# A change to a kernel

A Trainium2 kernel in raw Bass. Each change is traced through the code before it is run; then its result is given, and at the end why.

## The inputs

The reference program's inputs, by name, type and shape:

~~~text
x: float32 [4, 512, 512]
ctx_1024: float32 [4, 512, 256]
L0_attn_w_atten: float32 [1536, 512]
L0_attn_w_proj: float32 [512, 512]
L0_xattn_Wq: float32 [128, 256]
L0_xattn_bq: float32 [128]
L0_xattn_Wk: float32 [128, 256]
L0_xattn_bk: float32 [128]
L0_ffn_W_router: float32 [512, 8]
L0_ffn_We_gate: float32 [8, 512, 352]
L0_ffn_We_up: float32 [8, 512, 352]
L0_ffn_We_down: float32 [8, 352, 512]
L0_ffn_Ws_gate: float32 [512, 704]
L0_ffn_Ws_up: float32 [512, 704]
L0_ffn_Ws_down: float32 [704, 512]
~~~

## The kernel

This version passes the check below. Parts that the changes do not touch are left out, as marked.

~~~python
from contextlib import ExitStack
import numpy as np
import concourse.bass as bass
from concourse import mybir
P = 128
F32 = mybir.dt.float32
F32R = mybir.dt.float32r
I32 = mybir.dt.int32
ALU = mybir.AluOpType
ACT = mybir.ActivationFunctionType
AX_X = mybir.AxisListType.X
BATCHES, TOKENS, DIM = 4, 512, 512
CTX = 256
HEADS, HDIM = 16, 32
EXPERTS, EDIM = 8, 352
SHARED = 2
SLOTS = EXPERTS + SHARED
TT = TOKENS // P
TILES = BATCHES * TT
CC = DIM // P
GROUPS = HEADS * HDIM // P
GH = P // HDIM
STEPS = GROUPS * TT
# ... lines 24 to 27 left out
SLOT_COLS = ROUTED_TILES + 2
GU_SIZE, D_SIZE = SLOTS * 2 * DIM * EDIM, SLOTS * EDIM * DIM
EXP_LAG, INVERT_LAG, TURN_LAG, WEIGH_LAG = 1, 2, 3, 4
HCHUNKS = [(f * P, min(P, EDIM - f * P)) for f in range((EDIM + P - 1) // P)]
NF = len(HCHUNKS)
# ... lines 33 to 35 left out
LOWEST = -3e38
PLACES = STEPS * GH
FFN_PLACE = BATCHES * PLACES + 4
QUERIES, KEYS = (-1, -1, 1, 1), (3, 5, 7, 7)
# ... lines 40 to 46 stand in the diff
SAME_VALUE_COPIES = (13, 16, 24, 26)
# ... lines 48 to 61 stand in the diff
    energy=(12, 13, 15, 16), energy_max=(12, 13, 15, 16), energy_exp=(14, 15, 16, 21), energy_divide=(15, 18, 21, 25),
    attention_turn=(32, 34, 34, 35), attention_copy=(33, 34, 35, 35),
    second_stats=(23, 31, 31, 32), second_variance=(33,), second_scale=(36, 37, 40, 41), second_turn=(40, 41, 42, 43),
# ... lines 65 to 71 stand in the diff
    project=((16, 16, 17, 17), (18, 18, 19, 19), (20, 20, 21, 21), (22, 22, 23, 23)), add_projected=(18, 20, 22, 24),
    second_stats=(19, 21, 23, 25), second_variance=(26,), attention_turn=(25, 26, 27, 27), attention_copy=(25, 26, 27, 28),
# ... lines 74 to 80 stand in the diff
            return stack.enter_context(nc.sbuf_tensor(name, shape, dt))
        def sem(name):
            return stack.enter_context(nc.semaphore(name))
        def under(name, shape, dt=F32):
            with ExitStack() as at:
                return at.enter_context(nc.sbuf_tensor(name, shape, dt))
        with ExitStack() as low:
            xnT_low = low.enter_context(nc.sbuf_tensor("xnT_low", [P, CC, TOKENS], F32R))
            wqk_high = [low.enter_context(nc.sbuf_tensor(f"wqk_high{g}", [P, CC, 2 * P], F32R)) for g in range(GROUPS)]
        acc = sb("acc", [P, TILES, DIM])
        ident = sb("ident", [P, P])
# ... lines 92 to 100 left out
        def sb(name, shape, dt=F32):
            return attention.enter_context(nc.sbuf_tensor(name, shape, dt))
# ... lines 103 to 108 left out
        assert (2 + CC + 4) * TOKENS >= 2 * CC * EDIM + NF * DIM
        def stack_slot(slot):
            return [sb(f"{name}{slot}", [3 * HDIM, GH, TOKENS], F32R) for name in ("qs", "ks")]
        def group_weights(g):
            raw = under(f"wqk{g}", [P, CC, 2 * P])
# ... lines 114 to 140 left out
        bias_sb = sb("bias_sb", [P, 2])
# ... lines 142 to 160 left out
        silu_unused = sb("silu_unused", [P, 1])
# ... lines 162 to 171 left out
        RES = (BATCHES - 1) * TT
        def weight_pieces():
            values = [tuple(w[:, c:c + 2, :] for w in (wv_sb, wv_high, wv_low)) for c in (0, 2)]
            groups = [(wqk[g][:], wqk_high[g][:], wqk_low[g][:]) for g in range(GROUPS)]
            return [groups[0]] + values + groups[1:]
# ... lines 177 to 187 left out
        def sb(name, shape, dt=F32):
            return stack.enter_context(nc.sbuf_tensor(name, shape, dt))
        gu_raw = sb("gu_raw", [P, 2 * CC, EDIM])
        d_raw = sb("d_raw", [P, NF, DIM])
        gu_hi, d_hi, gu_lo, d_lo = [], [], [], []
# ... lines 193 to 198 left out
        class Path:
            def __init__(self, name, xT_bank, buffers):
# ... lines 201 to 211 left out
                self.h_done = sem(name + "_h_done")
                self.hT_mm = sem(name + "_hT_mm")
# ... lines 214 to 216 left out
                self.y_out = sem(name + "_y_out")
        G_BANK, U_BANK, HT_BANK, Y_BANK, COUNT_BANK = 0, 1, 5, 3, 7
        shared = Path("shared", None, 2)
        sg = sb("sg", [P, EDIM])
        hidden = sb("hidden", [P, NF * P])
        h_hi = sb("h_hi", [P, NF, P], F32R)
        h_lo = sb("h_lo", [P, NF, P], F32R)
# ... lines 224 to 236 left out
        both = sb("both", [P, TILES, EXPERTS])
        tots = sb("tots", [P, TILES, EXPERTS])
        before = sb("before", [P, TILES + 1, EXPERTS])
# ... lines 240 to 252 left out
        ps = stack.enter_context(nc.psum_tensor("ps", [P, 8, 512], F32))
        S_BANK, T_BANK, O_BANK, QK_BANK, X_BANK = 0, 2, 4, 5, 6
        HALVES = (slice(0, TOKENS // 2), slice(TOKENS // 2, TOKENS))
# ... lines 256 to 265 left out
        def unit(G, i, half=0):
            return 2 * G + i + 2 if G else 2 * half + i
# ... lines 268 to 274 left out
                return X_BANK + t % 2
            return X_BANK if t % 2 == (b == 1) else QK_BANK
        def first_norm_places(b):
# ... lines 278 to 288 stand in the diff
        TABLE_PLACES = (36, 36, 37, 37, 38, 38, 39, 39)
        LAG, STORE_LAG = 2, 5
        def shared_step(place):
# ... lines 292 to 300 left out
        def group_start(G):
            b, g = divmod(G, GROUPS)
            return b * PLACES + (g - 1) * STEPS if g else (b - 1) * PLACES
        def units_at(place, early_at, first_at, at):
            return [(G, i) for G in range(1, ALL_GROUPS)
                    for i, when in enumerate(early_at[G] if G in early_at else at if G % GROUPS else first_at)
                    if group_start(G) + when == place]
        def chunks_at(place, start, at):
            return [c for c in range(CC) if max(0, start + at[c]) == place]
        def tiles_at(place, start, at):
            return [t for t, when in enumerate(at) if start + when == place]
        def cross_at(place):
            for p in range(BATCHES):
                since = place - (p + 1) * PLACES
# ... lines 315 to 322 left out
        w_high = sem("w_high")
        w_split = sem("w_split")
# ... lines 325 to 333 left out
        v_mm = sem("v_mm")
        v_done = sem("v_done")
        qk_mm = sem("qk_mm")
# ... lines 337 to 394 left out
        y_stored = sem("y_stored")
        y_all = sem("y_all")
        y_cleared = sem("y_cleared")
# ... lines 398 to 403 stand in the diff
        W_LOADS = 5
        STACK = 2 * 3 * 16
        ROUTER_LINKS = 20
        def weight_chunks(gu, d):
            return ([gu[:, i:i + 2, :] for i in range(0, 2 * CC, 2)] +
                    [d[:, 0:NF - 1, :], d[0:HCHUNKS[-1][1], NF - 1, :]])
# ... lines 410 to 416 left out
        out_v = out.rearrange("(t p) d -> p t d", p=P)
# ... lines 418 to 424 left out
        def _(sp):
            def stack_high(G, i, half=0, cols=slice(0, TOKENS), done=stacked):
                sp.wait_ge(rope_high, unit(G, i, half) + 1)
                for j in ((0, 1), (0, 2))[i]:
                    sp.dma_start(stacks[G % 2][i][j * HDIM:(j + 1) * HDIM, :, cols].bitcast(F32),
                                 rope_b[i][:, cols]).then_inc(done, 16)
            def stack_low(G, i, half=0, cols=slice(0, TOKENS), done=stacked):
                j = (2, 1)[i]
                sp.wait_ge(rope_done, unit(G, i, half) + 1)
                sp.dma_start(stacks[G % 2][i][j * HDIM:(j + 1) * HDIM, :, cols].bitcast(F32),
                             rope_a[i][:, cols]).then_inc(done, 16)
# ... lines 436 to 444 left out
            def load_residual(p):
# ... lines 446 to 448 left out
                sp.dma_start(acc[:, RES:RES + TT, :], x_v[p]).then_inc(residual_loaded, 16)
# ... lines 450 to 453 left out
            def store_mixed(p):
                sp.wait_ge(xm_added, p * TT + TT)
                sp.dma_start(mixed_v[:, p * TT:(p + 1) * TT, :], acc[:, RES:RES + TT, :]).then_inc(mixed_stored, 16)
# ... lines 457 to 465 left out
            def load_weights(s):
                if not isinstance(s, int) or s:
                    sp.wait_ge(lo_made, s * WC)
                f0, fn = HCHUNKS[-1]
# ... lines 470 to 472 left out
                sp.dma_start(d_raw[0:fn, NF - 1, :], d_v[bass.ds(s * EDIM + f0, fn), :]).then_inc(raw_loaded, 16)
# ... lines 474 to 503 left out
            for place in range(FFN_PLACE):
# ... lines 505 to 516 left out
                b, at = divmod(place, PLACES)
# ... lines 518 to 526 left out
                if place == LOAD_ACC:
                    sp.wait_ge(qk_mm, unit(ALL_GROUPS - 1, 1) + 1)
                    sp.wait_ge(v_mm, TILES)
                    sp.wait_ge(mixed_stored, 16 * (BATCHES - 2))
                    sp.dma_start(acc[:, 0:2 * TT, :], mixed_v[:, 0:2 * TT, :]).then_inc(acc_loaded, 16)
# ... lines 532 to 547 left out
            sp.dma_start(acc[:, 2 * TT:RES, :], mixed_v[:, 2 * TT:RES, :]).then_inc(acc_loaded, 16)
# ... lines 549 to 560 left out
            def store_tiles(e):
                lo, hi = block_range(sp, e)
                with sp.Fori(lo, hi) as j:
                    sp.wait_ge(routed.y_out, j + 2)
# ... lines 565 to 578 left out
            sp.nop().then_inc(y_all, 1)
            for j in range(TILES + 3, 2 * TILES + STORE_LAG):
                if j < 2 * TILES:
                    load_tokens(j)
# ... lines 583 to 592 stand in the diff
            nc.gpsimd.memset(ident[:], 0.0).then_inc(zeroed, 1)
            nc.gpsimd.memset(power[:], -0.5).then_inc(zeroed, 1)
            pool.wait_ge(zeroed, 3)
            nc.gpsimd.affine_select(out=ident[:], in_=ident[:], compare_op=ALU.not_equal, fill=1.0, base=0,
# ... lines 597 to 610 left out
            def times_sine(G, i, half=0, cols=slice(0, TOKENS)):
                low = rope_a[i][:, cols]
                pool.wait_ge(rope_raw, 2 * unit(G, i, half) + 1)
                nc.gpsimd.tensor_tensor(low, low, sin_sb[:, cols], ALU.mult).then_inc(rope_sine, 1)
            def low_of_sum(G, i, half=0, cols=slice(0, TOKENS)):
# ... lines 616 to 621 stand in the diff
                        root(norm2, p)
                    if since in when["third_variance"]:
                        root(norm3, p)
            first_root(0)
            first_root(1)
            pool.wait_ge(tables_loaded, 32)
            for half in range(2):
                times_sine(0, 0, half, HALVES[half])
                times_sine(0, 1, half, HALVES[half])
                low_of_sum(0, 0, half, HALVES[half])
                low_of_sum(0, 1, half, HALVES[half])
            for place in range(FFN_PLACE):
                for G, i in units_at(place, OWN_RAW, FIRST_ROPE_RAW, ROPE_RAW):
                    times_sine(G, i)
                for G, i in units_at(place, OWN_SUM, FIRST_ROPE_SUM, ROPE_SUM):
# ... lines 637 to 642 stand in the diff
            pool.wait_ge(r_link, BATCHES * ROUTER_LINKS)
            pool.wait_ge(xn3_stored, 16 * BATCHES)
            nc.gpsimd.iota(lanes[:], pattern=[[1, P]], base=0, channel_multiplier=0,
                           allow_small_or_imprecise_dtypes=True).then_inc(consts_b, 1)
# ... lines 647 to 696 left out
        def _(act):
            def copy_turned(norm, k, t, dst, bank):
                act.wait_ge(norm.turned, k * TT + t + 1)
                nc.scalar.copy(dst, ps[:, bank, :].rearrange("p (c n) -> p c n", c=CC)).then_inc(norm.copied, 1)
# ... lines 701 to 703 left out
            pieces = weight_pieces()
            def weight_high(k):
                raw, high, low = pieces[k]
                nc.scalar.copy(high, raw).then_inc(w_high, 1)
# ... lines 708 to 714 left out
            def copy_probsT(n, h):
# ... lines 716 to 719 left out
                nc.scalar.copy(probsT[n % 2][:, h, 0:w], ps[:, T_BANK + h % 2, 0:w]).then_inc(pT_done, 1)
# ... lines 721 to 727 left out
            def copy_values(b, t, bank):
                act.wait_ge(v_mm, b * TT + t + 1)
                if b == 2:
                    act.wait_ge(pv_mm, b * STEPS)
                nc.scalar.copy(value_tile(b, t), ps[:, bank, :].rearrange("p (g n) -> p g n", g=GROUPS)).then_inc(v_done, 1)
            def cross(place):
                for p, since, when in cross_at(place):
                    for i in tiles_at(since, 0, when["context_copy"]):
                        act.wait_ge(qk2_mm, 2 * p + 2)
                        nc.scalar.activation(ctx_sb[:, i, :], ps[:, X_BANK + 1 - i, :], ACT.Identity,
                                             bias=bias_sb[:, i:i + 1], scale=1.0).then_inc(qk2_done, 1)
                    for t in tiles_at(since, 0, when["energy_exp"]):
# ... lines 740 to 745 left out
                        nc.scalar.activation(xn[:, t, :], ps[:, X_BANK + t % 2, :], ACT.Exp, bias=a_nb[:, t:t + 1],
                                             scale=1.0, accum_out=a_sums[:, t:t + 1]).then_inc(e_exp, 1)
                    for t in tiles_at(since, 0, when["attention_copy"]):
                        act.wait_ge(aT_mm, p * TT + t + 1)
                        act.wait_ge(proj_mm, p * TT + TT)
                        nc.scalar.copy(attT[:, :, t * P:(t + 1) * P],
# ... lines 752 to 758 left out
                    for t in tiles_at(since, 0, when["third_copy"]):
                        copy_turned(norm3, p, t, xn_xT[:, t, :, :], X_BANK + t % 2)
                    if since in when["router_copy"]:
                        act.wait_ge(r_mm, p + 1)
# ... lines 763 to 769 stand in the diff
                src, dst = weight_chunks(gu_raw, d_raw)[i], weight_chunks(gu_hi[buf], d_hi[buf])[i]
                nc.scalar.copy(dst, src).then_inc(hi_made, 1)
            def attend(place):
# ... lines 773 to 784 left out
                for b in range(BATCHES):
                    for t in tiles_at(place, b * PLACES, value_places(b)[1]):
                        copy_values(b, t, QK_BANK if b else FIRST_VALUE_BANKS[t])
                for b in range(1, BATCHES):
                    for t in tiles_at(place, (b - 1) * PLACES, first_norm_places(b)["copy"]):
                        copy_first_turned(b, t)
                for k, at in enumerate(SPLIT_WEIGHTS):
                    if place == at:
                        weight_high(k)
                cross(place)
                if place in SPLIT_PLACES:
                    if place == SPLIT_PLACES[0]:
                        act.wait_ge(raw_loaded, RAW)
                        act.wait_ge(s_mm, (ALL_STEPS - TT) * GH)
                    high_part(0, 0, SPLIT_PLACES.index(place))
            def split(n, buf, parts):
                for i in parts:
                    high_part(n, buf, i)
            def turn(path, j):
# ... lines 804 to 810 left out
                nc.scalar.copy(path.xT_hi[buf][:], source.rearrange("p (c n) -> p c n", c=CC)).then_inc(path.xT_hi_done, 1)
            def silu(path, j):
                act.wait_ge(path.gu_mm, j + 1)
                nc.scalar.activation(sg[:], ps[:, G_BANK, 0:EDIM], ACT.Silu).then_inc(path.sg_done, 1)
            def hidden_high(path, j):
                act.wait_ge(path.hT_mm, j + 1)
                nc.scalar.copy(h_hi[:], ps[:, HT_BANK, 0:NF * P].rearrange("p (f n) -> p f n", f=NF))\
                    .then_inc(path.h_hi_done, 1)
            def put_routed(j):
                act.wait_ge(routed.y_mm, j + 1)
                act.wait_ge(y_stored, j * 16 + 16)
                nc.scalar.copy(y_sb[:], ps[:, Y_BANK, :]).then_inc(routed.y_out, 1)
            def stack_first_keys(half, done):
                cols = HALVES[half]
                act.wait_ge(rope_high, unit(0, 1, half) + 1)
                for j in (0, 2):
                    act.dma_start(stacks[0][1][j * HDIM:(j + 1) * HDIM, :, cols].bitcast(F32), rope_b[1][:, cols])\
                        .then_inc(done, 16)
                act.wait_ge(rope_done, unit(0, 1, half) + 1)
                act.dma_start(stacks[0][1][HDIM:2 * HDIM, :, cols].bitcast(F32), rope_a[1][:, cols]).then_inc(done, 16)
            for t in range(TT):
                copy_first_turned(0, t)
            for half, done in enumerate((stacked_first, stacked)):
# ... lines 834 to 836 left out
            turn(shared, 0)
            for place in range(SHARED_PLACES):
                for half in range(2):
                    attend(FFN_PLACE + 2 * place + half)
# ... lines 841 to 854 stand in the diff
                    high_part(1, 1, place - NEXT_SPLIT)
            hidden_high(shared, TILES - 1)
            act.wait_ge(slots_ready, 2)
            for e in range(EXPERTS):
                lo, hi = block_range(act, e)
# ... lines 860 to 868 stand in the diff
                if e == 0:
                    act.wait_ge(shared.y_mm, TILES)
                split(e + 2, e % 2, range(CC, WC))
                with act.Fori(lo + 1, hi) as j:
                    silu(routed, j)
                    turn(routed, j + 1)
                    put_routed(j - 1)
                    hidden_high(routed, j)
            for j in range(TILES, 2 * TILES):
                if j + 1 < 2 * TILES:
                    turn(shared, j + 1)
                silu(shared, j)
# ... lines 881 to 887 stand in the diff
            for _ in range(WARM):
                nc.tensor.matmul(ps[:, S_BANK, 0:P], mask[:, 0:P], mask[:, 0:P], start=True, stop=True)
            pe.wait_ge(consts, 3)
            def turn_tile(norm, k, t, bank):
                pe.wait_ge(norm.scaled, k * TT + t + 1)
                for c in range(CC):
                    part = xn_xT[:, t, c, :] if norm is norm1 else xn[:, t, c * P:(c + 1) * P]
                    last = nc.tensor.transpose(ps[:, bank, c * P:(c + 1) * P], part, ident[:])
                last.then_inc(norm.turned, 1)
            def turn_first(b, t):
                if t < 2:
                    if b == 1 or t == 1:
                        pe.wait_ge(rope_raw, 2 * unit(GROUPS * b - 1, t if b == 1 else 1) + 2)
# ... lines 901 to 922 left out
            def project_qk(G, i, chunks, bank, cols=slice(0, TOKENS)):
                b, g = divmod(G, GROUPS)
                if 0 in chunks and G:
                    if i:
                        before = (G - 1, 1) if bank == X_BANK else (0, 1) if bank == O_BANK else (G, 0)
                        pe.wait_ge(rope_raw, 2 * unit(*before) + 2)
                    elif g == 0:
                        pe.wait_ge(xnT_low_done, (b - 1) * TT + TT)
                    elif G == 1:
                        pe.wait_ge(rope_raw, 2 * unit(0, 0) + 2)
                    elif b == 2 and g == 1:
                        pe.wait_ge(rope_raw, 2 * unit(G - 1, 1) + 2)
                    else:
                        pe.wait_ge(v_done, b * TT + ((0, 2, 4) if b == 2 else (1, 3, 4))[g - 1])
                        if b == 0:
                            pe.wait_ge(rope_raw, 2 * unit(G - 1, 0) + 2)
                if 0 in chunks and b:
                    pe.wait_ge(w_split, WEIGHTS_SPLIT[g])
                at = slice(i * P, (i + 1) * P)
                high, low = wqk_high[g], wqk_low[g]
                products = ((high, xnT_high), (high, xnT_low), (low, xnT_high)) if b else ((wqk[g], xnT),)
                for c in chunks:
                    for k, (w, xT) in enumerate(products):
                        last = nc.tensor.matmul(ps[:, bank, cols], w[:, c, at], xT[:, c, cols],
                                                start=(c == 0 and k == 0), stop=(c == CC - 1 and k == len(products) - 1))
                if CC - 1 in chunks:
                    last.then_inc(qk_mm, 1)
            def values(b, t, chunks, bank=QK_BANK):
                if 0 in chunks:
# ... lines 952 to 954 left out
                    elif t == 0:
                        pe.wait_ge(rope_raw, 2 * unit(GROUPS * b + (b == 2), 1) + 2)
                        pe.wait_ge(w_split, 3)
                    elif b == 2 and t != 2:
                        pe.wait_ge(v_done, b * TT + t)
                    elif t == 1:
                        pe.wait_ge(rope_raw, 2 * unit(GROUPS * b + 1, 1) + 2)
                    elif t == 2 and b != 2:
                        pe.wait_ge(v_done, b * TT + 2)
                    else:
                        pe.wait_ge(rope_raw, 2 * unit(GROUPS * b + 2, 1) + 2)
# ... lines 966 to 970 left out
                if CC - 1 in chunks:
                    v.then_inc(v_mm, 1)
# ... lines 973 to 984 left out
            def turn_probs(n, h):
# ... lines 986 to 992 left out
                for j in range(n % TT + 1):
                    last = nc.tensor.transpose(ps[:, T_BANK + h % 2, j * P:(j + 1) * P],
                                               probs[n % TT][:, h, j * P:(j + 1) * P], ident[:])
                last.then_inc(pT_mm, 1)
# ... lines 997 to 1002 left out
            def weigh(n):
# ... lines 1004 to 1010 left out
                for j in range(i + 1):
                    v = value_tile(b, j)
                    for h in range(GH):
                        last = nc.tensor.matmul(ps[h * HDIM:(h + 1) * HDIM, O_BANK, i * P:(i + 1) * P],
# ... lines 1015 to 1017 left out
                last.then_inc(pv_mm, 1)
# ... lines 1019 to 1033 left out
            def project_context(p, i):
# ... lines 1035 to 1044 left out
                for c in range(NCTX):
                    last = nc.tensor.matmul(ps[:, X_BANK + 1 - i, :], w[:, c, :], ctx_sb[:, c, :],
                                            start=(c == 0), stop=(c == NCTX - 1))
                last.then_inc(qk2_mm, 1)
# ... lines 1049 to 1055 left out
            def turn_attention(p, t):
# ... lines 1057 to 1061 left out
                for c in range(TT):
                    last = nc.tensor.transpose(ps[:, X_BANK + t % 2, c * P:(c + 1) * P],
                                               xn[:, t, c * P:(c + 1) * P], ident[:])
                last.then_inc(aT_mm, 1)
            def mix(p, t, chunks):
# ... lines 1067 to 1076 left out
                for c in chunks:
                    last = nc.tensor.matmul(ps[:, X_BANK + t % 2, :], xn_xT[:, t, c, :], attT[:, c, :],
                                            start=(c == 0), stop=(c == TT - 1))
                if TT - 1 in chunks:
                    last.then_inc(xm_mm, 1)
            def router(p):
                pe.wait_ge(norm3.copied, p * TT + TT)
                for c in range(CC):
                    last = nc.tensor.matmul(ps[c * HDIM:(c + 1) * HDIM, X_BANK, :], wr_sb[:, c, :], xn_xT[:, :, c, :],
                                            start=True, stop=True, skip_group_check=True)
                last.then_inc(r_mm, 1)
            def turn_router(p):
                pe.wait_ge(r_copied, p + 1)
                for t in range(TT):
                    last = nc.tensor.transpose(ps[:, X_BANK, t * P:(t + 1) * P], logits_sb(p)[:, t * P:(t + 1) * P], ident[:])
                last.then_inc(r_turned, 1)
# ... lines 1093 to 1140 left out
                    for t in tiles_at(place, (b - 1) * PLACES, first_norm_places(b)["turn"]):
                        turn_first(b, t)
                cross(place)
            def turn(path, j):
                pe.wait_ge(path.x_loaded, j + 1)
                for c in range(CC):
                    last = nc.tensor.transpose(ps[:, path.xT_bank, c * P:(c + 1) * P], path.x[:, c * P:(c + 1) * P], ident[:])
                last.then_inc(path.x_turned, 1)
            def gate_up(path, j, buf, chunks=range(CC)):
# ... lines 1150 to 1152 left out
                high, low = path.xT_hi[k], path.xT_lo[k]
                for c in chunks:
                    for i, (xT, w) in enumerate(((high, gu_hi[buf]), (high, gu_lo[buf]), (low, gu_hi[buf]))):
                        for m, bank in enumerate((G_BANK, U_BANK)):
                            last = nc.tensor.matmul(ps[:, bank, 0:EDIM], xT[:, c, :], w[:, m * CC + c, :],
                                                    start=(c == 0 and i == 0), stop=(c == CC - 1 and i == 2))
                if chunks[-1] == CC - 1:
                    last.then_inc(path.gu_mm, 1)
            def down(path, j, buf):
                pe.wait_ge(path.hT_done, j + 1)
                for f, (f0, fn) in enumerate(HCHUNKS):
                    for i, (h, w) in enumerate(((h_hi, d_hi[buf]), (h_hi, d_lo[buf]), (h_lo, d_hi[buf]))):
                        last = nc.tensor.matmul(ps[:, Y_BANK, :], h[0:fn, f, :], w[0:fn, f, :],
                                                start=(f == 0 and i == 0), stop=(f == NF - 1 and i == 2))
                last.then_inc(path.y_mm, 1)
            def turn_hidden(path, j):
                pe.wait_ge(path.h_done, j + 1)
                for f in range(NF):
                    last = nc.tensor.transpose(ps[:, HT_BANK, f * P:(f + 1) * P], hidden[:, f * P:(f + 1) * P], ident[:])
                last.then_inc(path.hT_mm, 1)
# ... lines 1173 to 1186 left out
            for place in range(SHARED_PLACES):
# ... lines 1188 to 1196 left out
                for part in tiles_at(place, 0, TABLE_PLACES):
                    pe.wait_ge(columns_made, 1 + part * LANE_PART // TILES)
                    pe.wait_ge(lanes_made, part + 1)
                    for i in range(part * LANE_PART, (part + 1) * LANE_PART):
                        last = nc.tensor.matmul(ps[:, COUNT_BANK, 2 * P:2 * P + SLOT_COLS], in_lane[:, i, :],
                                                in_column[:, i, :], start=(i == 0), stop=(i == 2 * TILES - 1))
                    if part == len(TABLE_PLACES) - 1:
                        last.then_inc(table_mm, 1)
# ... lines 1205 to 1214 left out
                if j >= 0 and step == 2:
                    if j:
                        pe.wait_ge(shared.y_out, j)
                        down(shared, j - 1, 0)
                    turn_hidden(shared, j)
            pe.wait_ge(slots_ready, 2)
            for e in range(EXPERTS):
# ... lines 1222 to 1226 left out
                turn(routed, lo + 1)
                if e == 0:
                    pe.wait_ge(shared.y_out, TILES)
                    down(shared, TILES - 1, 0)
                else:
                    pe.wait_ge(routed.y_out, lo)
                    down(routed, lo - 1, e % 2)
                turn_hidden(routed, lo)
                if e == 0:
                    pe.wait_ge(shared.y_out, TILES + 1)
                with pe.Fori(lo + 1, hi) as j:
                    gate_up(routed, j, (e + 1) % 2)
                    turn(routed, j + 1)
                    pe.wait_ge(routed.y_out, j)
                    down(routed, j - 1, (e + 1) % 2)
                    turn_hidden(routed, j)
            pe.wait_ge(lo_made, SLOTS * WC)
            for j in range(TILES, 2 * TILES):
                gate_up(shared, j, 1)
                if j == TILES:
                    total = pe.value_load(first_i[0:1, EXPERTS:EXPERTS + 1], min_val=EXPERTS * LEAST, max_val=ROUTED_TILES)
                    pe.wait_ge(routed.y_out, total)
                    down(routed, total - 1, 0)
                else:
                    if j == TILES + 1:
# ... lines 1252 to 1260 stand in the diff
            def tile_stats(norm, b, t):
                source = raw_x(t) if norm is norm1 else acc[:, RES + t, :]
                nc.vector.bn_stats(norm.stats[:, t, :], source).then_inc(norm.stats_made, 1)
            def variances(norm, k):
# ... lines 1265 to 1267 left out
                for t in range(TT):
                    nc.vector.bn_aggr(norm.mv[:, t, :], norm.stats[:, t, :]).then_inc(norm.stats_made, 1)
                dve.wait_ge(norm.stats_made, k * per + per)
                nc.vector.tensor_scalar(norm.veps[:], norm.mv[:, :, 1], EPS, None, ALU.add).then_inc(norm.var_made, 1)
            def scale(norm, k, b, t):
                if t == 0:
                    dve.wait_ge(norm.root_made, k + 1 + (norm is norm1 and k > 0))
# ... lines 1275 to 1289 stand in the diff
                if G:
                    dve.wait_ge(stacked_first, STACK)
                    dve.wait_ge(stacked, G * STACK)
                dve.wait_ge(qk_mm, unit(G, i, half) + 1)
                pass_wait(dve)
                nc.vector.stream_shuffle(low, raw, swap).then_inc(rope_raw, 1)
                nc.vector.tensor_tensor(high, raw, cos_sb[:, cols], ALU.mult).then_inc(rope_raw, 1)
            def rope_add(G, i, half=0, cols=slice(0, TOKENS)):
                low, high = rope_a[i][:, cols], rope_b[i][:, cols]
                dve.wait_ge(rope_sine, unit(G, i, half) + 1)
                dve.wait_ge(rope_raw, 2 * unit(G, i, half) + 2)
                nc.vector.tensor_tensor(low, low, high, ALU.add).then_inc(rope_sum, 1)
                dve.wait_ge(rope_sum, unit(G, i, half) + 1)
                nc.vector.tensor_copy(high.bitcast(F32R), low).then_inc(rope_high, 1)
            def mask_and_max(n, h):
# ... lines 1305 to 1309 left out
                nc.vector.tensor_tensor_reduce(probs[n % TT][:, h, 0:w], ps[:, S_BANK + h % 2, 0:w],
                                               mask[:, TOKENS - w:], 1.0, LOWEST, ALU.add, ALU.max,
# ... lines 1312 to 1335 left out
            def add_to_residual(p, t, ready, added):
# ... lines 1337 to 1339 left out
                at = acc[:, RES + t, :]
                nc.vector.tensor_tensor(at, at, ps[:, X_BANK + t % 2, :], ALU.add)\
                    .then_inc(added, 1)
            def first_norm(place):
                b = place // PLACES + 1
                if b < BATCHES:
                    start = (b - 1) * PLACES
                    for t in tiles_at(place, start, first_norm_places(b)["stats"]):
# ... lines 1348 to 1353 left out
                    for t in tiles_at(place, start, first_norm_places(b)["scale"]):
                        scale(norm1, b, b, t)
                    for t in tiles_at(place, start, first_norm_places(b)["low"]):
                        dve.wait_ge(norm1.copied, b * TT + t + 1)
                        cols = slice(t * P, (t + 1) * P)
                        nc.vector.tensor_tensor(xnT_low[:, :, cols], ps[:, first_bank(b, t), :].rearrange("p (c n) -> p c n", c=CC),
                                                xnT_high[:, :, cols].bitcast(F32), ALU.subtract).then_inc(xnT_low_done, 1)
# ... lines 1361 to 1370 left out
            def route(b, part):
# ... lines 1372 to 1379 left out
                if part == 0:
# ... lines 1381 to 1383 left out
                    nc.vector.tensor_tensor(r_t[:], r_lg[:], wide(r_m[:]), ALU.subtract).then_inc(r_shift, 1)
# ... lines 1385 to 1405 left out
            def cross(place):
                for p, since, when in cross_at(place):
# ... lines 1408 to 1435 left out
                    if since in when["route"]:
                        route(p, when["route"].index(since))
            def low_part(n, buf, i):
                dve.wait_ge(hi_made, n * WC + (i + 1))
                src, high, dst = (weight_chunks(gu, d)[i] for gu, d in
                                  ((gu_raw, d_raw), (gu_hi[buf], d_hi[buf]), (gu_lo[buf], d_lo[buf])))
                nc.vector.tensor_tensor(dst, src, high.bitcast(F32), ALU.subtract).then_inc(lo_made, 1)
            def first_stats(half):
# ... lines 1444 to 1450 left out
                for t in tiles:
                    nc.vector.bn_aggr(norm1.mv[:, t, :], norm1.stats[:, t, :]).then_inc(norm1.stats_made, 1)
                dve.wait_ge(norm1.stats_made, 4 * half + 4)
                at = slice(2 * half, 2 * half + 2)
                nc.vector.tensor_scalar(norm1.veps[:, at], norm1.mv[:, at, 1], EPS, None, ALU.add).then_inc(norm1.var_made, 1)
            def attend(place):
# ... lines 1457 to 1464 left out
                    normalise(n // TT)
                for G, i in units_at(place, OWN_RAW, FIRST_ROPE_RAW, ROPE_RAW):
                    rope_products(G, i, qk_bank(G, i))
# ... lines 1468 to 1475 stand in the diff
            for path in (shared, routed):
                dve.nop().then_inc(path.y_out, 1)
            dve.nop().then_inc(y_stored, 16)
# ... lines 1479 to 1484 left out
            def add_choices():
                dve.wait_ge(xn3_stored, 16 * BATCHES)
                nc.vector.tensor_tensor(both[:], onehot[:, 0], onehot[:, 1], ALU.add).then_inc(both_done, 1)
                link(nc.vector.memset(before[:, 0, :], 0.0))
                link(nc.vector.memset(first[:, 0:1], 0.0))
            def count_tokens():
# ... lines 1491 to 1495 left out
                for step in range(TILES.bit_length() - 1):
# ... lines 1497 to 1500 left out
                    link(nc.vector.tensor_tensor(dst[:, by:, :], src[:, by:, :], src[:, 0:TILES - by, :], ALU.add))
            def place_experts():
                link(nc.vector.tensor_tensor(more[:], before[:, TILES, :].unsqueeze(2)
                                             .to_broadcast([P, EXPERTS, TILES - LEAST]), steps[:], ALU.is_gt))
                link(nc.vector.tensor_reduce(nblk[:], more[:], AX_X, ALU.add))
                link(nc.vector.tensor_scalar(nblk[:], nblk[:], float(LEAST), None, ALU.add))
# ... lines 1507 to 1531 left out
            def mark_lanes(part):
                at = slice(part * LANE_PART, (part + 1) * LANE_PART)
# ... lines 1534 to 1536 left out
            def turn(path, j):
# ... lines 1538 to 1540 left out
                nc.vector.tensor_tensor(path.xT_lo[buf][:], source.rearrange("p (c n) -> p c n", c=CC),
                                        path.xT_hi[buf][:].bitcast(F32), ALU.subtract).then_inc(path.xT_done, 1)
            def gate_by_up(path, j):
                dve.wait_ge(path.sg_done, j + 1)
                nc.vector.tensor_tensor(hidden[:, 0:EDIM], sg[:], ps[:, U_BANK, 0:EDIM], ALU.mult).then_inc(path.h_done, 1)
            def hidden_low(path, j):
                dve.wait_ge(path.h_hi_done, j + 1)
                nc.vector.tensor_tensor(h_lo[:], ps[:, HT_BANK, 0:NF * P].rearrange("p (f n) -> p f n", f=NF),
                                        h_hi[:].bitcast(F32), ALU.subtract).then_inc(path.hT_done, 1)
            def add_shared(j):
                dve.wait_ge(shared.y_mm, j + 1)
                if j == 0:
                    dve.wait_ge(acc_loaded, 32)
                if j >= TILES:
                    dve.wait_ge(shared.y_out, j - TILES + 2)
                nc.vector.tensor_tensor(acc[:, j % TILES, :], acc[:, j % TILES, :], ps[:, Y_BANK, :], ALU.add)\
                    .then_inc(shared.y_out, 1)
            def add_picked(t):
                dve.wait_ge(pick_loaded[t % 2], (t // 2) * 32 + 32)
                if t < TILES - 1:
                    dve.wait_ge(shared.y_out, TILES + t + 2)
                else:
                    dve.wait_ge(shared.y_out, t + 2)
                for k in range(2):
                    nc.vector.scalar_tensor_tensor(
                        out=acc[:, t, :], in0=picked[:, t % 2, k, :], scalar=weight[:, k, t:t + 1], in1=acc[:, t, :],
                        op0=ALU.mult, op1=ALU.add).then_inc(acc_link, 1)
# ... lines 1568 to 1588 left out
            nc.vector.memset(hidden[:, EDIM:NF * P], 0.0).then_inc(padded, 1)
            dve.wait_ge(padded, 1)
            turn(shared, 0)
            for place in range(SHARED_PLACES):
# ... lines 1593 to 1597 left out
                if j >= 0 and step == 2:
                    gate_by_up(shared, j)
                    if j == TILES - 1:
                        turn(routed, 0)
                if j >= 1 and step == 0:
                    if j >= 2:
                        add_shared(j - 2)
                    hidden_low(shared, j - 1)
# ... lines 1606 to 1617 left out
                if place in COLUMN_PLACES:
                    mark_columns(COLUMN_PLACES.index(place))
                for part, at in enumerate(LANE_PLACES):
                    if place == at:
# ... lines 1622 to 1625 left out
                if place - NEXT_SPLIT in range(WC):
                    low_part(1, 1, place - NEXT_SPLIT)
            add_shared(TILES - 2)
            hidden_low(shared, TILES - 1)
            for e in range(EXPERTS):
# ... lines 1631 to 1640 stand in the diff
                for i in range(CC, WC):
                    low_part(e + 2, e % 2, i)
                with dve.Fori(lo + 1, hi) as j:
                    gate_by_up(routed, j)
                    turn(routed, j + 1)
                    hidden_low(routed, j)
            for j in range(TILES, 2 * TILES):
                if j + 1 < 2 * TILES:
                    turn(shared, j + 1)
# ... lines 1650 to 1656 stand in the diff
                        add_picked(t - LAG)
                    elif t == TILES // 2:
                        add_picked(t - LAG)
                        add_picked(t - 1)
# ... lines 1661 to 1667 stand in the diff
    by_feature = np.repeat(np.arange(HDIM // 2), 2)
    sign = np.tile(np.array([-1.0, 1.0], np.float32), HDIM // 2)
    cos = np.cos(angle)[:, by_feature].T
# ... lines 1671 to 1676 left out
def kernel(**inputs):
# ... lines 1678 to 1682 left out
    gate, up = (np.split(i[n], SHARED, axis=1) for n in ("L0_ffn_Ws_gate", "L0_ffn_Ws_up"))
    first_gu, second_gu = (np.stack([g, u])[None] for g, u in zip(gate, up))
    first_d, second_d = (d[None] for d in np.split(i["L0_ffn_Ws_down"], SHARED, axis=0))
# ... lines 1686 to 1703 left out
~~~

## The check

Each version is built for the chip and then run in the instruction-level simulator with its race detector on. The run must end, and the outputs must be finite and agree with the reference within bounds. A version can fail by a data race, a semaphore race, a deadlock, NaN or inf, wrong values, a read of memory that it has not written, or a refusal by the build. The simulator fills memory that was never written with NaN and refuses most reads of bytes that still belong to an earlier tile. The race detector takes semaphore waits and drains, with what follows from them, as order. Queue order serves between TensorE's matmuls and transposes, except in the row-tile case below; on another engine it does not order a compute instruction's write after an earlier compute instruction's read, whatever the distance. It also counts as data races, when nothing orders them, two engines on one PSUM bank and 32-partition quadrant, reads included; two matmuls from different row tiles of one tiling mode into one bank and quadrant; and two Pool instructions in which different Q7 cores both read or both write the same 16 partitions, the cores being counted from each operand's start partition. A wait on an engine's compute instruction covers its earlier compute instructions. Most reads of SBUF or PSUM bytes last written under another tensor's name are refused, padding included.

## Change 1, to the kernel above

~~~diff
--- before.py
+++ after.py
@@ -40,7 +40,7 @@
 ROPE_RAW, ROPE_SUM = (1, 7), (4, 9)
 FIRST_QUERIES, FIRST_KEYS = (45, 45, 46, 47), (50, 51, 51, 52)
 FIRST_ROPE_RAW, FIRST_ROPE_SUM = (47, 53), (49, 55)
-SPLIT_WEIGHTS = (28, 46, 52, 57, 70, 78)
+SPLIT_WEIGHTS = (18, 46, 52, 57, 70, 78)
 VALUES = ((-5, -5, -3, -3), (9, 9, 10, 10), (11, 12, 12, 14), (24, 24, 25, 26))
 VALUE_COPIES = (-3, 10, 14, 26)
 SAME_VALUES = ((9, 9, 10, 11), (14, 15, 15, 16), (24, 24, 24, 24), (25, 25, 26, 26))
@@ -48,14 +48,14 @@
 OWN_QUERIES = {1: (1, 1, 1, 4), 2: (-2, -2, -1, 0), 3: (-11, -9, -6, -2), 4: (46, 47, 47, 48),
                10: (1, 1, 2, 2), 15: (-1, -1, 1, 1)}
 OWN_KEYS = {1: (3, 7, 7, 7), 2: (0, 2, 3, 3), 3: (-1, 1, 3, 3), 4: (48, 49, 51, 51), 10: (4, 5, 7, 7), 15: (3, 3, 4, 5)}
-OWN_RAW = {1: (5, 8), 2: (0, 5), 3: (0, 7), 4: (49, 55), 10: (2, 7), 15: (1, 5)}
-OWN_SUM = {1: (7, 10), 2: (3, 8), 3: (3, 9), 4: (51, 57), 10: (5, 9), 15: (3, 7)}
+OWN_RAW = {1: (5, 8), 2: (0, 5), 3: (0, 7), 4: (49, 55), 10: (2, 7), 15: (1, 6)}
+OWN_SUM = {1: (7, 10), 2: (3, 8), 3: (3, 9), 4: (51, 57), 10: (5, 9), 15: (3, 8)}
 FIRST_VALUES = ((-1, -1, -1, -1), (5, 7, 7, 9), (9, 10, 10, 10), (10, 10, 12, 13))
 FIRST_VALUE_COPIES = (-1, 10, 11, 14)
-LN1 = dict(stats=(13, 15, 17, 19), variance=(22,), scale=(25, 27, 28, 29), turn=(39, 40, 41, 42), copy=(39, 40, 41, 42),
-           low=(40, 41, 42, 43))
-FIRST_LN1 = dict(LN1, stats=(22, 25, 27, 29), variance=(31,), scale=(33, 34, 35, 36), turn=(40, 41, 42, 43), copy=(40, 41, 42, 43),
-                 low=(41, 42, 43, 44))
+LN1 = dict(stats=(13, 15, 17, 19), variance=(22,), scale=(25, 27, 28, 29), turn=(39, 40, 42, 43), copy=(39, 40, 42, 43),
+           low=(40, 41, 43, 44))
+FIRST_LN1 = dict(LN1, stats=(22, 25, 27, 29), variance=(31,), scale=(34, 36, 37, 38), turn=(40, 41, 43, 44), copy=(40, 41, 43, 44),
+                 low=(41, 42, 44, 45))
 CROSS = dict(
     project=((17, 18, 19, 19), (23, 24, 25, 26), (22, 23, 25, 30), (30, 31, 31, 32)), add_projected=(20, 26, 31, 32),
     context=(2, 8), context_copy=(7, 9),
@@ -65,7 +65,7 @@
     second_copy=(40, 41, 42, 43),
     mix=((44, 44, 45, 45), (46, 46, 49, 49), (47, 47, 53, 55), (55, 55, 57, 57)), add_mixed=(46, 49, 55, 57),
     third_stats=(47, 51, 55, 58), third_variance=(59,), third_scale=(60, 60, 60, 63), third_turn=(61, 61, 62, 65),
-    third_copy=(61, 62, 63, 64), store_mixed=(59,), store=(63,), store_turned=(67,), router=(67,), router_copy=(68,), router_turn=(69,), route=(70, 72, 87))
+    third_copy=(61, 62, 63, 64), store_mixed=(59,), store=(63,), store_turned=(67,), router=(67,), router_copy=(68,), router_turn=(69,), route=(70, 72, 87), route_exp=(70,))
 LAST_CROSS = dict(
     CROSS, context=(2, 7), context_copy=(7, 9), energy=(10, 11, 14, 15), energy_max=(10, 11, 14, 15),
     energy_exp=(12, 14, 15, 16), energy_divide=(14, 18, 19, 20),
@@ -74,7 +74,7 @@
     second_scale=(28, 28, 29, 29), second_turn=(30, 30, 31, 31), second_copy=(30, 31, 31, 32),
     mix=((33, 33, 34, 34), (35, 35, 36, 36), (37, 37, 38, 38), (39, 39, 40, 40)), add_mixed=(35, 37, 39, 41),
     third_stats=(36, 38, 40, 42), third_variance=(43,), third_scale=(45, 45, 46, 46), third_turn=(47, 47, 48, 48),
-    third_copy=(47, 48, 48, 49), store_mixed=(), router=(50,), router_copy=(50,), router_turn=(52,), route=(52, 53, 54))
+    third_copy=(47, 48, 48, 49), store_mixed=(), router=(50,), router_copy=(51,), router_turn=(52,), route=(53, 55, 56), route_exp=(54,))
 def build(nc, x, ctxT, waT, wpT, wqT, wkT, bq, bk, wr, we, cosT, sinT, out):
     with ExitStack() as stack:
         def sb(name, shape, dt=F32):
@@ -278,11 +278,14 @@
             return LN1 if b > 1 else FIRST_LN1
         def second_bank(p, t):
             return X_BANK + (t % 2 if p == BATCHES - 1 else 1)
-        SPLIT_PLACES = tuple((BATCHES - 1) * PLACES + at for at in (54, 56, 58, 60, 62, 64))
+        SPLIT_PLACES = tuple((BATCHES - 1) * PLACES + at for at in (51, 52, 53, 55, 65, 67))
         CONSTS, LANE_PART = 7, 4
         WARM = 13
         SHARED_PLACES = 1 + 3 * TILES
         NEXT_SPLIT = 15
+        SILU_PLACES = (1, 25)
+        SOONER = 3
+        LAST_HT_BANKS, LAST_Y_BANKS = (HT_BANK, 4, 6), (Y_BANK, 2)
         BOTH_PLACE, COUNT_PLACE, SUM_PLACE, EXPERT_PLACE, ROW_PLACE, SLOT_PLACE = 27, 28, 29, 30, 31, 32
         COLUMN_PLACES = (33, 34)
         LANE_PLACES = (33, 34, 35, 35, 36, 36, 37, 37)
@@ -398,6 +401,10 @@
         pick_loaded = [sem("pick_loaded0"), sem("pick_loaded1")]
         acc_link = sem("acc_link")
         stored = sem("stored")
+        last_high = sem("last_high")
+        last_low = sem("last_low")
+        last_y = sem("last_y")
+        last_out = sem("last_out")
         waited = sem("waited")
         def pass_wait(eng):
             eng.nop().then_inc(waited, 1)
@@ -583,10 +590,12 @@
                 t = j - TILES - STORE_LAG
                 if t >= 0:
                     sp.wait_ge(acc_link, 2 * (t + 1))
-                    if t == TILES - 1:
-                        sp.wait_ge(shared.y_out, 2 * TILES + 1)
-                    sp.dma_start(out_v[:, t, :], acc[:, t, :]).then_inc(stored, 16)
-            sp.wait_ge(stored, 16 * TILES)
+                    if t < TILES - 1:
+                        sp.dma_start(out_v[:, t, :], acc[:, t, :]).then_inc(stored, 16)
+            for half, cols in enumerate(HALVES):
+                sp.wait_ge(last_out, half + 1)
+                sp.dma_start(out_v[:, TILES - 1, cols], acc[:, TILES - 1, cols]).then_inc(stored, 16)
+            sp.wait_ge(stored, 16 * (TILES + 1))
         @block.gpsimd
         def _(pool):
             nc.gpsimd.memset(mask[:], 0.0).then_inc(zeroed, 1)
@@ -616,6 +625,15 @@
                 low, high = rope_a[i][:, cols], rope_b[i][:, cols]
                 pool.wait_ge(rope_high, unit(G, i, half) + 1)
                 nc.gpsimd.tensor_tensor(low.bitcast(F32R), low, high, ALU.subtract).then_inc(rope_done, 1)
+            pieces = weight_pieces()
+            def weight_low(k):
+                raw, high, low = pieces[k]
+                pool.wait_ge(w_high, k + 1)
+                if k in (1, 2):
+                    pool.wait_ge(v_mm, TT)
+                else:
+                    pool.wait_ge(qk_mm, unit(max(k - 2, 0), 1, 1 if k == 0 else 0) + 1)
+                nc.gpsimd.tensor_tensor(low, raw, high.bitcast(F32), ALU.subtract).then_inc(w_split, 1)
             def cross(place):
                 for p, since, when in cross_at(place):
                     if since in when["second_variance"]:
@@ -637,6 +655,8 @@
                     low_of_sum(G, i)
                 if place // PLACES < BATCHES - 1 and place % PLACES in (LN1 if place // PLACES else FIRST_LN1)["variance"]:
                     root(norm1, place // PLACES + 1)
+                if place - 1 in SPLIT_WEIGHTS:
+                    weight_low(SPLIT_WEIGHTS.index(place - 1))
                 cross(place)
             for place in range(FFN_PLACE, FFN_PLACE + 2 * SHARED_PLACES):
                 cross(place)
@@ -763,7 +783,7 @@
                         if p < BATCHES - 1:
                             act.wait_ge(xn3_stored, 16 * (p + 1))
                         nc.scalar.copy(logits_sb(p), ps[:, X_BANK, :]).then_inc(r_copied, 1)
-                    if since == when["route"][0]:
+                    if since in when["route_exp"]:
                         act.wait_ge(r_shift, p + 1)
                         nc.scalar.activation(r_sc[:], r_t[:], ACT.Exp).then_inc(r_exp, 1)
             def high_part(n, buf, i):
@@ -841,14 +861,14 @@
                 j, step = shared_step(place)
                 if j >= 0 and step == 1:
                     turn(shared, j + 1)
-                    if j == 0:
-                        nc.scalar.activation(silu_unused[:], bias_sb[:, 0:1], ACT.Silu)
                 if j >= 0 and step == 2:
                     silu(shared, j)
                     if j == TILES - 1:
                         turn(routed, 0)
                 if j >= 1 and step == 0:
                     hidden_high(shared, j - 1)
+                if place in SILU_PLACES:
+                    nc.scalar.activation(silu_unused[:], bias_sb[:, 0:1], ACT.Silu)
                 if place - NEXT_SPLIT in range(WC):
                     if place == NEXT_SPLIT:
                         act.wait_ge(raw_loaded, 2 * RAW)
@@ -860,9 +880,10 @@
                 if e == 0:
                     lo = 0
                 act.wait_ge(raw_loaded, (e + 3) * RAW)
-                split(e + 2, e % 2, range(CC))
+                split(e + 2, e % 2, range(SOONER))
                 silu(routed, lo)
                 turn(routed, lo + 1)
+                split(e + 2, e % 2, range(SOONER, CC))
                 if e:
                     put_routed(lo - 1)
                 hidden_high(routed, lo)
@@ -881,7 +902,11 @@
                 if j == TILES:
                     total = act.value_load(first_i[0:1, EXPERTS:EXPERTS + 1], min_val=EXPERTS * LEAST, max_val=ROUTED_TILES)
                     put_routed(total - 1)
-                hidden_high(shared, j)
+                if j < 2 * TILES - 1:
+                    hidden_high(shared, j)
+            act.wait_ge(shared.hT_mm, 2 * TILES)
+            for f in range(NF):
+                nc.scalar.copy(h_hi[:, f, :], ps[:, LAST_HT_BANKS[f], 0:P]).then_inc(last_high, 1)
         @block.tensor
         def _(pe):
             pe.wait_ge(zeroed, 1)
@@ -1252,9 +1277,21 @@
                         pe.wait_ge(routed.y_out, total + 1)
                     pe.wait_ge(shared.y_out, j)
                     down(shared, j - 1, 1)
-                turn_hidden(shared, j)
+                if j < 2 * TILES - 1:
+                    turn_hidden(shared, j)
+            pe.wait_ge(shared.h_done, 2 * TILES)
+            for f in range(NF):
+                last = nc.tensor.transpose(ps[:, LAST_HT_BANKS[f], 0:P], hidden[:, f * P:(f + 1) * P], ident[:])
+            last.then_inc(shared.hT_mm, 1)
             pe.wait_ge(shared.y_out, 2 * TILES)
-            down(shared, 2 * TILES - 1, 1)
+            for half, cols in enumerate(HALVES):
+                for f, (f0, fn) in enumerate(HCHUNKS):
+                    if half == 0:
+                        pe.wait_ge(last_low, f + 1)
+                    for i, (h, w) in enumerate(((h_hi, d_hi[1]), (h_hi, d_lo[1]), (h_lo, d_hi[1]))):
+                        last = nc.tensor.matmul(ps[:, LAST_Y_BANKS[half], cols], h[0:fn, f, :], w[0:fn, f, cols],
+                                                start=(f == 0 and i == 0), stop=(f == NF - 1 and i == 2))
+                last.then_inc(last_y, 1)
         @block.vector
         def _(dve):
             dve.wait_ge(consts, 3)
@@ -1275,15 +1312,6 @@
                 source, dst = (raw_x(t), raw_x(t)) if norm is norm1 else (acc[:, RES + t, :], xn[:, t, :])
                 nc.vector.tensor_scalar(dst, source, norm.mv[:, t, 0:1], norm.rstd[:, t:t + 1],
                                         ALU.subtract, ALU.mult).then_inc(norm.scaled, 1)
-            pieces = weight_pieces()
-            def weight_low(k):
-                raw, high, low = pieces[k]
-                dve.wait_ge(w_high, k + 1)
-                if k in (1, 2):
-                    dve.wait_ge(v_mm, TT)
-                else:
-                    dve.wait_ge(qk_mm, unit(max(k - 2, 0), 1, 1 if k == 0 else 0) + 1)
-                nc.vector.tensor_tensor(low, raw, high.bitcast(F32), ALU.subtract).then_inc(w_split, 1)
             swap = [i ^ GH for i in range(32)]
             def rope_products(G, i, bank, half=0, cols=slice(0, TOKENS)):
                 raw, low, high = ps[:, bank, cols], rope_a[i][:, cols], rope_b[i][:, cols]
@@ -1468,8 +1496,6 @@
                 for G, i in units_at(place, OWN_SUM, FIRST_ROPE_SUM, ROPE_SUM):
                     rope_add(G, i)
                 first_norm(place)
-                if place - 2 in SPLIT_WEIGHTS:
-                    weight_low(SPLIT_WEIGHTS.index(place - 2))
                 cross(place)
                 if place - 1 in SPLIT_PLACES:
                     low_part(0, 0, SPLIT_PLACES.index(place - 1))
@@ -1631,10 +1657,12 @@
                 lo, hi = block_range(dve, e)
                 if e == 0:
                     lo = 0
-                for i in range(CC):
+                for i in range(SOONER):
                     low_part(e + 2, e % 2, i)
                 gate_by_up(routed, lo)
                 turn(routed, lo + 1)
+                for i in range(SOONER, CC):
+                    low_part(e + 2, e % 2, i)
                 if e == 0:
                     add_shared(TILES - 1)
                 hidden_low(routed, lo)
@@ -1650,7 +1678,13 @@
                 gate_by_up(shared, j)
                 if j > TILES:
                     add_shared(j - 1)
-                hidden_low(shared, j)
+                if j < 2 * TILES - 1:
+                    hidden_low(shared, j)
+                else:
+                    for f in range(NF):
+                        dve.wait_ge(last_high, f + 1)
+                        nc.vector.tensor_tensor(h_lo[:, f, :], ps[:, LAST_HT_BANKS[f], 0:P], h_hi[:, f, :].bitcast(F32),
+                                                ALU.subtract).then_inc(last_low, 1)
                 t = j - TILES
                 if t >= LAG:
                     if t < TILES // 2:
@@ -1661,7 +1695,10 @@
                     else:
                         add_picked(t - 1)
             add_picked(TILES - 1)
-            add_shared(2 * TILES - 1)
+            for half, cols in enumerate(HALVES):
+                dve.wait_ge(last_y, half + 1)
+                at = acc[:, TILES - 1, cols]
+                nc.vector.tensor_tensor(at, at, ps[:, LAST_Y_BANKS[half], cols], ALU.add).then_inc(last_out, 1)
 def rope_tables():
     theta = (1.0 / np.float32(10000.0) ** (np.arange(0, HDIM, 2, dtype=np.float32) / np.float32(HDIM))).astype(np.float32)
     angle = np.outer(np.arange(TOKENS, dtype=np.float32), theta).astype(np.float32)
~~~

### Trace

1. Hunks in order.
- `SPLIT_WEIGHTS[0]` 28 to 18: ScalarE `weight_high(0)`, `w_high`.
- `OWN_RAW[15]` (1,5) to (1,6), `OWN_SUM[15]` (3,7) to (3,8): `rope_*` semaphores.
- `LN1`, `FIRST_LN1`: scale, turn, copy, low move later; banks `X_BANK`, `QK_BANK`.
- `CROSS`, `LAST_CROSS`: new key `route_exp`; last `router_copy` 51, `route` (53,55,56).
- `SPLIT_PLACES` retimed; new `SILU_PLACES`, `SOONER`, `LAST_HT_BANKS` = (5,4,6), `LAST_Y_BANKS` = (3,2).
- Semaphores `last_high`, `last_low`, `last_y`, `last_out`.
- SP: tile 15 stored in two `HALVES`; `stored` ends at 272.
- `weight_low` moves from VectorE (place-2) to Pool (place-1); `w_split`.
- ScalarE: Exp at `route_exp`, dummy Silu moved, `split` cut at `SOONER`, last `hidden_high` per chunk.
- TensorE: last transposes into three banks, last `down` in two halves.
- VectorE: `low_part` cut at `SOONER`, last `hidden_low` per chunk, last add in halves.

2. Numbers: TT=4, TILES=16, STEPS=16, PLACES=64, FFN_PLACE=260, NF=3, SHARED_PLACES=49. `weight_chunks` gives 4+2 = 6 pieces, so WC=6 with CC=4. `HALVES` are 0:256 and 256:512; TOKENS = DIM = 512, so they cover a row of `acc` and `out`.

3. `weight_low` on Pool, legality. `raw`, `high` and `low` are SBUF tensors. The Trainium skill, "GPSIMD Engine Reference", bars only PSUM here and lists `tensor_tensor` on this engine. The output dtype of `wqk_low` and `wv_low` is declared in lines left out; an F32R output on Pool also appears in `low_of_sum`. All operands start at partition 0, so each Q7 core keeps its own 16 partitions, also against the neighbouring `times_sine`, `low_of_sum` and `root`.

4. Its waits are carried over whole: `w_high >= k+1`, then `v_mm >= 4` for k=1,2, and `qk_mm` for the rest. k=0: unit(0,1,1)=3, needs 4. k=3: unit(1,1)=5, needs 6. k=5: unit(3,1)=9, needs 10. These order the write after TensorE's last read of the raw weights. Pool is now the sole incrementer of `w_split`, in order k=0..5, so `pe.wait_ge(w_split, 3)` still means pieces 0 to 2.

5. Can Pool's new waits close a cycle? Pool places: 19, 47, 53, 58, 71, 79. At 19, `w_high` 1 comes from ScalarE at 18 and `qk_mm` 4 from the prologue. TensorE first needs `w_split` for G=4 at `OWN_QUERIES[4]` = 46. At 47, `v_mm` 4 was reached by place 13 (`FIRST_VALUES`). At 58, `qk_mm` 6 is G=1's keys at place 7. Batch 1 values, t=0, run at 64-5 = 59 and need `w_split` 3 from place 53. Each waited event sits at an earlier place.

6. Did VectorE lean on the removed waits? They were `w_high`, `v_mm >= 4` and `qk_mm`. `rope_products` has its own `qk_mm` wait. The `low` step writes `xnT_low` after `norm1.copied`, behind TensorE's turn, which follows that engine's earlier matmul reads. The move of `weight_high(0)` to 18 writes `wqk_high0`, whose bytes are released by the `low` stack before `acc` is allocated. Whether they still hold batch data at place 18 depends on the residual handling and on waits in lines left out.

7. `LN1` retime. `first_bank` for b=1: t=1,3 in `X_BANK`, t=0,2 in `QK_BANK`; b=2: t=0,2 in bank 6, t=1,3 in bank 5. b=1: turn 40,41,43,44; low 41,42,44,45. Turn 2 (43) follows low 0 (41), turn 3 (44) follows low 1 (42). G=4 queries at 46 wait `xnT_low_done >= 4` from 45. For b≥2 low ends at 44 and `FIRST_QUERIES` start at 45. For b=2 no cross work runs yet in 64+39..44 beyond p=0, whose `second_bank` is 7 and whose `mix` tile 0 takes bank 6 at 44; turn 2 wrote bank 6 at 42 and low 2 read it at 43. The waits in `mix` are left out; place order is consistent.

8. `OWN_RAW[15]`: group_start = 192+2·16 = 224. Keys finish at +5, products at +6, sum at +8. Unit order on `rope_raw` is unchanged.

9. Last router: router 50, copy 51, turn 52, route part 0 at 53 (`r_shift`), Exp 54, parts at 55, 56. Monotone, no cycle. For p<3 `route_exp` = 70 equals `route[0]`, as before.

10. `SPLIT_PLACES` = 243,244,245,247,257,259; `low_part` at +1 ends at 260 = FFN_PLACE. ScalarE calls `attend(FFN_PLACE + ...)` past that; VectorE's matching call is in lines left out. At 243 ScalarE waits `s_mm >= (64-4)*4 = 240`, three places earlier than before. `group_start` = b·64+(g-1)·16 with four scores per step shows batch 3's scores running over 192 to about 240+; group 15 is roped at 232 and its scores are the last 16. Score 240 ends group 14, whose rope finished near 217, so it is plausibly issued before 243. The score schedule itself is left out.

11. `SOONER`. `hi_made` and `lo_made` keep order 0,1,2,3,4,5. ScalarE part 3 now follows `silu` and `turn`; VectorE's `low_part` 3 follows `gate_by_up` and `turn`, waiting `hi_made` n·6+4, issued before `put_routed`. Part 3 writes `gu_hi[e%2]` later than before, behind `gu_mm >= lo+1`. TensorE's `gate_up` reads buffer (e+1)%2 meanwhile. No wait of ScalarE before part 3 needs VectorE work after `low_part` 3.

12. Last transposes, j=31. Bank 5: was last read by `hidden_low(30)`; `down(shared,30)` waits `hT_done >= 31`. Banks 4 and 6: are they `routed.xT_bank` or still read? `Path("shared", None, 2)` has no bank. The last routed `turn` on VectorE precedes `gate_by_up(31)`, and `pe.wait_ge(shared.h_done, 32)` covers it; ScalarE's precedes `silu(31)`, which `gate_by_up` waits on. `hT_mm` reaches 32 on the third transpose.

13. ScalarE copies wait `hT_mm >= 32`, covering `down(30)`'s reads of `h_hi` by TensorE order. VectorE reads bank f after `last_high >= f+1`, while ScalarE reads another bank. The Trainium skill, "PSUM — Partial Sum Buffer", allows two engines on different banks. `h_lo[:,f]` is written after `last_high`, behind `hT_mm` 32 and `down(30)`.

14. Last down. `shared.y_out` counts 1 nop plus adds 0..30 = 32, so bank 3 is free of `add_shared(30)`. Half 0 waits `last_low` 1,2,3; half 1 follows on the same queue. Half 0 writes bank 3 cols 0:256, half 1 bank 2 cols 256:512, each with `start` on its first matmul. Bank 2's earlier readers (`copy_probsT` among them) lie far behind `h_done` 32. VectorE reads bank 3 while TensorE writes bank 2.

15. The final adds read and write `acc[:,15,cols]` right after `add_picked(15)`, which writes `acc[:,15,:]` twice. The only printed wait is `last_y`. Does it cover `add_picked(15)`? `last_y` follows `y_out` 32 and `last_low` 3. `add_picked(15)` is issued after both, so a wait on `acc_link` or an explicit drain must order it. The old `add_shared(31)` waited `y_mm` 32 and `y_out >= 17`, neither covering it either, so the order must come from lines 1568 onward, which follow the increment at loop depth and are left out; the two k trips need such a wait or drain themselves. The order against `add_shared(15)` on the same tile is held by `add_picked`'s `y_out >= 17`.

16. SP waits `acc_link` 32, then `last_out` 1 and 2 before each half; `stored` totals 15·16+2·16 = 272 = 16·17.

17. No printed line shows a fault. The open points are the unseen wait after `add_picked`, the early `weight_high(0)` and the `s_mm` wait at 243. The riskiest new access is the bank 4 and 6 transposes, closed by `pe.wait_ge(shared.h_done, 2 * TILES)`. The version is expected to pass.

Verdict before the run: it passes the check (chance of passing: 73 in 100).

### Result

The version passed the check. It also gave the right result on a Trainium2 chip.

## Why change 1 passed

A near version failed with a data race:

~~~text
PsumBankConflict: PSUM bank conflict (core 0): DVE READ(ps) and the earlier Activation READ(ps) both use PSUM bank 5, partitions 0-31, and nothing orders them: the earlier instruction is Activation instruction #1009 and engine DVE is only synchronized with Activation instructions through #1007.
Prior Instruction I-3066 : ACT TensorCopy out=[dt.float32r@h_hi_set+256:[[384, 128], [1, 128]]] in=[dt.float32@ps_set+2816:[[4096, 128], [1, 128]]]  update:S[last_high]++1
[cut]
~~~

From that version to this one:

~~~diff
--- before.py
+++ after.py
@@ -286,4 +286,5 @@
         SILU_PLACES = (1, 25)
         SOONER = 3
+        LAST_HT_BANKS, LAST_Y_BANKS = (HT_BANK, 4, 6), (Y_BANK, 2)
         BOTH_PLACE, COUNT_PLACE, SUM_PLACE, EXPERT_PLACE, ROW_PLACE, SLOT_PLACE = 27, 28, 29, 30, 31, 32
         COLUMN_PLACES = (33, 34)
@@ -906,5 +907,5 @@
             act.wait_ge(shared.hT_mm, 2 * TILES)
             for f in range(NF):
-                nc.scalar.copy(h_hi[:, f, :], ps[:, HT_BANK, f * P:(f + 1) * P]).then_inc(last_high, 1)
+                nc.scalar.copy(h_hi[:, f, :], ps[:, LAST_HT_BANKS[f], 0:P]).then_inc(last_high, 1)
         @block.tensor
         def _(pe):
@@ -1277,5 +1278,10 @@
                     pe.wait_ge(shared.y_out, j)
                     down(shared, j - 1, 1)
-                turn_hidden(shared, j)
+                if j < 2 * TILES - 1:
+                    turn_hidden(shared, j)
+            pe.wait_ge(shared.h_done, 2 * TILES)
+            for f in range(NF):
+                last = nc.tensor.transpose(ps[:, LAST_HT_BANKS[f], 0:P], hidden[:, f * P:(f + 1) * P], ident[:])
+            last.then_inc(shared.hT_mm, 1)
             pe.wait_ge(shared.y_out, 2 * TILES)
             for half, cols in enumerate(HALVES):
@@ -1284,5 +1290,5 @@
                         pe.wait_ge(last_low, f + 1)
                     for i, (h, w) in enumerate(((h_hi, d_hi[1]), (h_hi, d_lo[1]), (h_lo, d_hi[1]))):
-                        last = nc.tensor.matmul(ps[:, Y_BANK, cols], h[0:fn, f, :], w[0:fn, f, cols],
+                        last = nc.tensor.matmul(ps[:, LAST_Y_BANKS[half], cols], h[0:fn, f, :], w[0:fn, f, cols],
                                                 start=(f == 0 and i == 0), stop=(f == NF - 1 and i == 2))
                 last.then_inc(last_y, 1)
@@ -1678,5 +1684,5 @@
                     for f in range(NF):
                         dve.wait_ge(last_high, f + 1)
-                        nc.vector.tensor_tensor(h_lo[:, f, :], ps[:, HT_BANK, f * P:(f + 1) * P], h_hi[:, f, :].bitcast(F32),
+                        nc.vector.tensor_tensor(h_lo[:, f, :], ps[:, LAST_HT_BANKS[f], 0:P], h_hi[:, f, :].bitcast(F32),
                                                 ALU.subtract).then_inc(last_low, 1)
                 t = j - TILES
@@ -1693,5 +1699,5 @@
                 dve.wait_ge(last_y, half + 1)
                 at = acc[:, TILES - 1, cols]
-                nc.vector.tensor_tensor(at, at, ps[:, Y_BANK, cols], ALU.add).then_inc(last_out, 1)
+                nc.vector.tensor_tensor(at, at, ps[:, LAST_Y_BANKS[half], cols], ALU.add).then_inc(last_out, 1)
 def rope_tables():
     theta = (1.0 / np.float32(10000.0) ** (np.arange(0, HDIM, 2, dtype=np.float32) / np.float32(HDIM))).astype(np.float32)
~~~

The last tile's hidden chunks are pipelined between two PSUM readers. ScalarE copies chunk f and increments `last_high`; VectorE waits only `dve.wait_ge(last_high, f + 1)`, so it can read chunk 0 while ScalarE still copies chunks 1 and 2. The check's rule, repeated in the message, is that two engines may not use one bank and quadrant unordered, reads included. The Trainium skill, "PSUM — Partial Sum Buffer", agrees: such reads collide on trn2 even on disjoint columns.

The near version kept all chunks in `HT_BANK`. The message's offset 2816 is 5·512+256, with `h_hi_set+256`: ScalarE's copy of chunk 2 in bank 5. VectorE was synchronized only through #1007, two before #1009, so its read is likely chunk 0. In the original kernel `hidden_low` reads the same bank safely, because `h_hi_done` follows one copy of all three chunks.

`LAST_HT_BANKS` = (5, 4, 6) gives each chunk its own bank, whose last ScalarE read the `f + 1` wait covers. `pe.wait_ge(shared.h_done, 2 * TILES)` precedes the new transposes. `LAST_Y_BANKS` = (3, 2) does the same for the output: after `last_y` reaches 1, VectorE reads bank 3 while TensorE writes bank 2. With both halves in `Y_BANK` that pair would likely conflict too (not run). This version also gave the right result on the chip.

The trace in hindsight. Step 13 decided it: VectorE reads bank f after `last_high >= f+1` while ScalarE is on another bank; step 14 closed the same risk for banks 3 and 2. Step 17 ranked the transposes into banks 4 and 6 as riskiest, whereas the near version failed on the read pair of step 13.

Steps 3, 6, 7, 10 and 15 rested on left-out lines; step 12 did not know `routed.xT_bank`. The pass settles those doubts for the check: Pool's output dtype builds, `weight_high(0)` at place 18 and the `s_mm` wait at 243 hold, and the final adds are ordered after `add_picked(15)`, by a wait or a drain that is not printed.

To carry over. When one whole-bank PSUM access is cut into chunks with a semaphore increment per chunk, check that the consumer's wait covers every access the other engine makes to that bank and quadrant, reads included. If it covers only the consumer's own chunk and nothing else orders the rest, the chunks must lie in different banks or quadrants.
